# First version: fused graph aggregation and top-2 mixture-of-experts layer with on-chip routing, row dispatch and hand-written semaphores

A Trainium2 kernel in raw Bass, reviewed for correctness before it was run.

## The reference

~~~python
import numpy as np
import jax
import jax.numpy as jnp
def _softmax(x, axis=-1):
    return jax.nn.softmax(x, axis=axis)
def _gelu(x):
    return jax.nn.gelu(x, approximate=True)
def _silu(x):
    return jax.nn.silu(x)
def _sigmoid(x):
    return jax.nn.sigmoid(x)
def _layernorm(x, axis=-1, eps=1e-05):
    m = jnp.mean(x, axis=axis, keepdims=True)
    v = jnp.var(x, axis=axis, keepdims=True)
    return (x - m) / jnp.sqrt(v + eps)
def _scatter_add(tgt, idx, src, axis=0):
    return tgt.at[idx].add(src)
def _segment_sum(src, seg, n):
    return jax.ops.segment_sum(src, seg, n)
kernel_name = 'mk_adj_ffn_d1_adj_r2_0ff995'
def setup_inputs(seed: int=0):
    np.random.seed(seed)
    _w = jnp.asarray
    def _rec_inputs():
        import jax
        import jax.numpy as jnp
        _gk = jax.random.key(seed)
        x = -0.0002928 + 1 * jax.random.normal(jax.random.fold_in(_gk, 1), (4096, 128), jnp.float32)
        _w = (1.0 + jnp.arange(4096, dtype=jnp.float32)) ** (-0.5)
        _w = _w / _w.mean()
        _pij = jnp.clip(0.00390625 * _w[:, None] * _w[None, :], 0.0, 1.0)
        _a = jax.random.uniform(jax.random.fold_in(_gk, 2), (4096, 4096)) < _pij
        _a = jnp.logical_or(_a, jnp.eye(4096, dtype=bool))
        _af = _a.astype(jnp.float32)
        _af = _af * jax.random.uniform(jax.random.fold_in(_gk, 3), (4096, 4096), jnp.float32, 0.05, 6.10351e-05)
        adj = _af
        return (x, adj)
    x, adj = _rec_inputs()
    def _L0_gnn_setup():
        import jax, jax.numpy as jnp
        import numpy as np
        N_NODES = 8192
        D_FEAT = 128
        key = jax.random.key(seed)
        k1, k2, k3 = jax.random.split(key, 3)
        x = jax.random.normal(k1, (N_NODES, D_FEAT), dtype=jnp.float32)
        adj_matrix = jax.random.uniform(k2, (N_NODES, N_NODES), dtype=jnp.float32) / N_NODES
        W = jax.random.normal(k3, (D_FEAT, D_FEAT), dtype=jnp.float32) / np.sqrt(D_FEAT)
        b = jnp.zeros((D_FEAT,), dtype=jnp.float32)
        return {'x': x, 'adj_matrix': adj_matrix, 'W': W, 'b': b}
    _L0_gnn_all = _L0_gnn_setup()
    _L0_gnn_in = {k: v for k, v in _L0_gnn_all.items() if k in ('W', 'b')}
    del _L0_gnn_all
    def _L0_ffn_setup():
        import jax, jax.numpy as jnp
        import numpy as np
        D_IN, D_HID, D_OUT = (128, 256, 128)
        N_EXPERTS, TOP_K = (64, 2)
        B, S = (8, 2048)
        key = jax.random.key(seed)
        ks = jax.random.split(key, 8)
        scale_in = 1.0 / np.sqrt(D_IN)
        scale_hid = 1.0 / np.sqrt(D_HID)
        return {'x': jax.random.normal(ks[0], (B, S, D_IN), dtype=jnp.float32), 'Wr': jax.random.uniform(ks[1], (D_IN, N_EXPERTS), jnp.float32, -scale_in, scale_in), 'br': jax.random.uniform(ks[2], (N_EXPERTS,), jnp.float32, -scale_in, scale_in), 'W1': jax.random.uniform(ks[3], (N_EXPERTS, D_IN, D_HID), jnp.float32, -scale_in, scale_in), 'b1': jax.random.uniform(ks[4], (N_EXPERTS, D_HID), jnp.float32, -scale_in, scale_in), 'W2': jax.random.uniform(ks[5], (N_EXPERTS, D_HID, D_OUT), jnp.float32, -scale_hid, scale_hid), 'b2': jax.random.uniform(ks[6], (N_EXPERTS, D_OUT), jnp.float32, -scale_hid, scale_hid)}
    _L0_ffn_all = _L0_ffn_setup()
    _L0_ffn_in = {k: v for k, v in _L0_ffn_all.items() if k in ('Wr', 'br', 'W1', 'b1', 'W2', 'b2')}
    del _L0_ffn_all
    return {'x': x, 'adj': adj, 'L0_gnn_W': _L0_gnn_in['W'], 'L0_gnn_b': _L0_gnn_in['b'], 'L0_ffn_Wr': _L0_ffn_in['Wr'], 'L0_ffn_br': _L0_ffn_in['br'], 'L0_ffn_W1': _L0_ffn_in['W1'], 'L0_ffn_b1': _L0_ffn_in['b1'], 'L0_ffn_W2': _L0_ffn_in['W2'], 'L0_ffn_b2': _L0_ffn_in['b2']}
def reference(x, adj, L0_gnn_W, L0_gnn_b, L0_ffn_Wr, L0_ffn_br, L0_ffn_W1, L0_ffn_b1, L0_ffn_W2, L0_ffn_b2):
    import jax
    import jax.numpy as jnp
    def _L0_gnn_ref(x, adj_matrix, W, b):
        import jax, jax.numpy as jnp
        import numpy as np
        N_NODES = 8192
        D_FEAT = 128
        h = jnp.einsum('nd,ed->ne', x, W) + b
        return jnp.matmul(adj_matrix, h)
    def _L0_ffn_ref(x, Wr, br, W1, b1, W2, b2):
        import jax, jax.numpy as jnp
        import numpy as np
        D_IN, D_HID, D_OUT = (128, 256, 128)
        N_EXPERTS, TOP_K = (64, 2)
        B, S = (8, 2048)
        Bx, Sx, D = x.shape
        xf = x.reshape(-1, D)
        T = xf.shape[0]
        E = Wr.shape[1]
        logits = xf @ Wr + br
        topk_logits, topk_idx = jax.lax.top_k(logits, TOP_K)
        gates = jax.nn.softmax(topk_logits, axis=1)
        combine = jnp.zeros((T, E), xf.dtype).at[jnp.arange(T)[:, None], topk_idx].add(gates)
        out = jnp.zeros((T, W2.shape[-1]), xf.dtype)
        for e in range(E):
            h = jax.nn.relu(xf @ W1[e] + b1[e])
            y = h @ W2[e] + b2[e]
            out = out + combine[:, e:e + 1] * y
        return out.reshape(Bx, Sx, -1)
    x = x + _L0_gnn_ref(_layernorm(x, axis=-1), adj, L0_gnn_W, L0_gnn_b)
    x = x + _L0_ffn_ref(_layernorm(x, axis=-1)[None], L0_ffn_Wr, L0_ffn_br, L0_ffn_W1, L0_ffn_b1, L0_ffn_W2, L0_ffn_b2)[0]
    return x
_drawn_inputs = setup_inputs
def setup_inputs(seed=0):
    import zlib
    import numpy as np
    out = dict(_drawn_inputs(seed))
    spreads = {'L0_gnn_b': (0.0, 0.1)}
    factors = {'L0_ffn_b1': 3.983}
    for name, (base, spread) in spreads.items():
        noise = np.random.default_rng([zlib.crc32(name.encode()), seed]).standard_normal(out[name].shape)
        drawn = base * np.exp(spread * noise) if base else spread * noise
        out[name] = jnp.asarray(drawn.astype(out[name].dtype))
    for name, factor in factors.items():
        out[name] = (out[name] * factor).astype(out[name].dtype)
    return out
~~~

## The kernel

A first version; none has passed the check yet.

The kernel keeps x and the projected features resident in SBUF and streams the transposed adjacency through eight slots. While the next chunk accumulates on TensorE, it normalises, routes and counts the current one. Each chosen (token, k) pair receives a row in 128-row blocks that are opened per expert as chunks arrive, and is scattered to DRAM with its gate and return address. The 128 blocks then run with the weights of their own expert only, and the scaled results are scattered back and added. The second bias goes in through a small matmul of the combine weights.

~~~python
import concourse.bass as bass
from concourse import mybir
from contextlib import ExitStack
P = 128
N = 4096
D = 128
HID = 256
E = 64
K = 2
EPS = 1e-5
R_STEPS = 36
TILES = N // P
TPC = 4
CHUNK = TPC * P
CHUNKS = N // CHUNK
SLOTS = 8
CPS = TILES // SLOTS
GROUP = 8
BLOCKS = (N * K + E * (P - 1)) // P + 1
TURN = 8
PAIR = 2
ROWS = BLOCKS * P
RW = D + 2
WCOLS = HID + HID // P * D + HID // P
C_ID, C_TRI, C_IOTA, C_DEST, C_BLK = 0, P, 2 * P, 2 * P + E, 2 * P + E + K * TILES
C_COLS = C_BLK + 1
TURNS = BLOCKS // TURN
assert BLOCKS == 128 and BLOCKS % TURN == 0
def gnn_moe(nc, x, adj_t, w_t, b, w_router, b_router, w_experts, b2, consts, out):
    F32, BF16 = mybir.dt.float32, mybir.dt.bfloat16
    I32, U32 = mybir.dt.int32, mybir.dt.uint32
    ALU, ACT, AX = mybir.AluOpType, mybir.ActivationFunctionType, mybir.AxisListType
    rows_dram = nc.dram_tensor("dispatched_rows", [ROWS, RW], F32)
    pair_out = nc.dram_tensor("pair_out", [K * N, D], F32)
    with ExitStack() as ctx:
        def sb(name, shape, dt=F32):
            return ctx.enter_context(nc.sbuf_tensor(name, shape, dt))
        def ps(name, shape=(P, 512)):
            return ctx.enter_context(nc.psum_tensor(name, list(shape), F32))
        def sem(name):
            return ctx.enter_context(nc.semaphore(name))
        cst = sb("cst", [P, C_COLS])
        ident = cst[:, C_ID:C_ID + P]
        iota_e = cst[:, C_IOTA:C_IOTA + E]
        block_start = cst[:, C_BLK:C_BLK + 1]
        tri = sb("tri", [P, P], BF16)
        ones = sb("ones", [P, P], BF16)
        eps = sb("eps", [P, 1])
        spare = sb("spare", [1, 1])
        wt = sb("wt", [P, D])
        b_bc = sb("b_bc", [P, D])
        wr = sb("wr", [P, E])
        br_bc = sb("br_bc", [P, E])
        b2_sb = sb("b2_sb", [2 * E, 2, D])
        zeros = sb("zeros", [P, 16 * RW])
        x_sb = sb("x_sb", [P, TILES, D])
        h_sb = sb("h_sb", [P, TILES, D])
        adj_sb = sb("adj_sb", [P, SLOTS, CPS, CHUNK])
        xn_t = sb("xn_t", [P, 2, P])
        h_stats = sb("h_stats", [P, TILES, 6])
        h_mv = sb("h_mv", [P, TILES, 2])
        h_rstd = sb("h_rstd", [P, TILES])
        h_sd = sb("h_sd", [P, TILES])
        agg_t = sb("agg_t", [P, CHUNK])
        stats = sb("stats", [P, TPC, 6])
        mv = sb("mv", [P, TPC, 2])
        sd = sb("sd", [P, TPC])
        rstd = sb("rstd", [P, TPC])
        xln = sb("xln", [P, TPC, D])
        xln_t = sb("xln_t", [P, CHUNK])
        logits = sb("logits", [P, TPC, E])
        top = sb("top", [P, TPC, 8])
        top_at = sb("top_at", [P, TPC, 8], U32)
        top_f = sb("top_f", [P, K, TPC])
        gap = sb("gap", [P, TPC])
        ex = sb("ex", [P, TPC])
        exp1 = sb("exp1", [P, TPC])
        gates = sb("gates", [P, K, TPC])
        onehot = sb("onehot", [P, K, TPC, E])
        chosen = sb("chosen", [P, TPC, E], BF16)
        weighted = sb("weighted", [P, K, TPC, E])
        combine = sb("combine", [P, TPC, E])
        combine_t = sb("combine_t", [P, CHUNK // 2])
        rank = sb("rank", [P, TPC, E])
        slot_a = sb("slot_a", [P, TPC, E])
        slot_b = sb("slot_b", [P, TPC, E])
        slot_c = sb("slot_c", [P, TPC, E])
        slot_k = sb("slot_k", [P, K, TPC])
        slot_of = sb("slot_of", [P, CHUNKS, K, TPC], U32)
        count = sb("count", [P, E])
        count_n = sb("count_n", [P, E])
        room = sb("room", [P, E])
        room_n = sb("room_n", [P, E])
        room_i = sb("room_i", [P, 2, E], I32)
        added = sb("added", [P, E])
        ends = sb("ends", [P, E])
        given = sb("given", [P, 1])
        shift = sb("shift", [P, E])
        shift_n = sb("shift_n", [P, E])
        shift_d = sb("shift_d", [P, E])
        opened = sb("opened", [P, E])
        zero_e = sb("zero_e", [P, E])
        le = sb("le", [P, E])
        le_n = sb("le_n", [P, 1])
        le_m = sb("le_m", [P, 1])
        expert_of = sb("expert_of", [P, 1])
        expert_row = sb("expert_row", [1, BLOCKS], I32)
        rows_sb = sb("rows_sb", [P, CHUNKS, K, TPC, RW])
        xb = sb("xb", [P, TURN // PAIR, PAIR, RW])
        wb = sb("wb", [P, TURN, WCOLS])
        xb_t = sb("xb_t", [P, 2, P])
        hid_t = sb("hid_t", [P, 2, HID // P, P])
        y_sb = sb("y_sb", [P, TURN, D])
        y_to = sb("y_to", [P, TURN], U32)
        pairs_sb = adj_sb[:, :, :, :].rearrange("p s c n -> p (s c n)")[:, 0:K * TILES * D].rearrange(
            "p (k t d) -> p k t d", k=K, d=D)
        acc = [ps(f"acc{i}") for i in range(2)]
        bank = [ps(f"bank{i}") for i in range(6)]
        agg_ps, xlnt_ps, logit_ps, rank_ps, combt_ps, bias_ps = bank
        consts_in, gnn_w_in, router_w_in = sem("consts_in"), sem("gnn_w_in"), sem("router_w_in")
        x_in = [sem(f"x_in{g}") for g in range(TILES // GROUP)]
        small_ready = sem("small_ready")
        adj_in = [sem(f"adj_in{s}") for s in range(SLOTS)]
        adj_used = sem("adj_used")
        b2_zeroed, zeros_set, rows_zeroed = sem("b2_zeroed"), sem("zeros_set"), sem("rows_zeroed")
        h_step, h_var, h_sqrt, xn_ready = sem("h_step"), sem("h_var"), sem("h_sqrt"), sem("xn_ready")
        xnt_done, xnt_copied, h_done, h_ready = sem("xnt_done"), sem("xnt_copied"), sem("h_done"), sem("h_ready")
        agg_copied, agg_back = sem("agg_copied"), sem("agg_back")
        r_step, var_ready, sd_ready = sem("r_step"), sem("var_ready"), sem("sd_ready")
        xln_ready, xlnt_done, xlnt_copied = sem("xln_ready"), sem("xlnt_done"), sem("xlnt_copied")
        logits_done, gap_ready, ex_ready = sem("logits_done"), sem("gap_ready"), sem("ex_ready")
        chosen_ready, rank_done, combine_ready = sem("chosen_ready"), sem("rank_done"), sem("combine_ready")
        combt_done, combt_copied, bias_done = sem("combt_done"), sem("combt_copied"), sem("bias_done")
        bias_added, rows_copied, slots_ready, gates_set = (
            sem("bias_added"), sem("rows_copied"), sem("slots_ready"), sem("gates_set"))
        dispatched = sem("dispatched")
        experts_turned, experts_known = sem("experts_turned"), sem("experts_known")
        xb_in = [sem(f"xb_in{s}") for s in range(TURN // PAIR)]
        xb_free = sem("xb_free")
        wb_in = [sem(f"wb_in{s}") for s in range(TURN)]
        xbt_done, xbt_copied, hid_done, hid_ready = sem("xbt_done"), sem("xbt_copied"), sem("hid_done"), sem("hid_ready")
        y_done, y_ready = sem("y_done"), sem("y_ready")
        y_out = [sem(f"y_out{s}") for s in range(TURN)]
        pairs_in = [sem(f"pairs_in{i}") for i in range(CHUNKS)]
        f_step, out_ready, stored = sem("f_step"), sem("out_ready"), sem("stored")
        block = ctx.enter_context(nc.Block())
        @block.sync
        def _(sp):
            xv = x.rearrange("(t p) d -> p t d", p=P)
            sp.dma_start(cst[:, :], consts).then_inc(consts_in, 16)
            for g in range(TILES // GROUP):
                sp.dma_start(x_sb[:, g * GROUP:(g + 1) * GROUP, :], xv[:, g * GROUP:(g + 1) * GROUP, :]).then_inc(x_in[g], 16)
                if g == 0:
                    sp.dma_start(wt[:, :], w_t).then_inc(gnn_w_in, 16)
                    sp.dma_start(b_bc[:, :], b.rearrange("(o d) -> o d", o=1).to_broadcast([P, D])).then_inc(gnn_w_in, 16)
            for s in range(SLOTS):
                sp.dma_start(adj_sb[:, s, :, :], adj_t[0, :, s * CPS:(s + 1) * CPS, :]).then_inc(adj_in[s], 16)
            sp.dma_start(wr[:, :], w_router).then_inc(router_w_in, 16)
            sp.dma_start(br_bc[:, :], b_router.rearrange("(o d) -> o d", o=1).to_broadcast([P, E])).then_inc(router_w_in, 16)
            sp.wait_ge(b2_zeroed, 1)
            for half in range(2):
                sp.dma_start(b2_sb[half * E:(half + 1) * E, half, :], b2).then_inc(router_w_in, 16)
            rows_z = rows_dram.ap().rearrange("(z p r) c -> z p (r c)", p=P, r=16)
            def load_chunk(j, zero_part):
                for s in range(SLOTS):
                    sp.wait_ge(adj_used, (j - 1) * SLOTS + s + 1)
                    sp.dma_start(adj_sb[:, s, :, :], adj_t[bass.ds(j, 1), :, s * CPS:(s + 1) * CPS, :].rearrange(
                        "o p c n -> p (o c) n")).then_inc(adj_in[s], 16)
                    if zero_part is not None and s % 2 == 1 and s < 7:
                        z = zero_part * 3 + s // 2
                        if z < rows_z.shape[0]:
                            if z == 0:
                                sp.wait_ge(zeros_set, 1)
                            sp.dma_start(rows_z[z], zeros[:, :]).then_inc(rows_zeroed, 16)
            for j in range(1, 4):
                load_chunk(j, j - 1)
            with sp.Fori(4, CHUNKS) as j:
                load_chunk(j, None)
            sp.wait_ge(dispatched, 16 * CHUNKS * K * TPC)
            sp.wait_ge(experts_known, 1)
            rows_v = rows_dram.ap().rearrange("(l u p) c -> l p u c", u=PAIR, p=P)
            def load_turn(i):
                for m in range(TURN):
                    n = TURN * i + m
                    first = isinstance(i, int)
                    if m % PAIR == 0:
                        if not first:
                            sp.wait_ge(xb_free, (TURN // PAIR) * (i - 1) + m // PAIR + 1)
                        sp.dma_start(xb[:, m // PAIR, :, :], rows_v[bass.ds((TURN // PAIR) * i + m // PAIR, 1), :, :, :].rearrange(
                            "o p u c -> p (o u) c")).then_inc(xb_in[m // PAIR], 16)
                    e = sp.value_load(expert_row[0:1, bass.ds(n, 1)], min_val=0, max_val=E - 1)
                    if not first:
                        sp.wait_ge(y_done, n - TURN + 1)
                    sp.dma_start(wb[:, m, :], w_experts[bass.ds(e, 1), :, :].rearrange("o p c -> p (o c)")).then_inc(wb_in[m], 16)
            load_turn(0)
            with sp.Fori(1, TURNS) as i:
                load_turn(i)
            for m in range(TURN):
                sp.wait_ge(y_out[m], 16 * TURNS)
            pv = pair_out.ap().rearrange("(k t p) d -> p k t d", k=K, p=P)
            for c in range(CHUNKS):
                ts = slice(c * TPC, (c + 1) * TPC)
                for k in range(K):
                    sp.dma_start(pairs_sb[:, k, ts, :], pv[:, k, ts, :]).then_inc(pairs_in[c], 16)
            ov = out.rearrange("(t p) d -> p t d", p=P)
            for c in range(CHUNKS):
                ts = slice(c * TPC, (c + 1) * TPC)
                sp.wait_ge(out_ready, c + 1)
                sp.dma_start(ov[:, ts, :], x_sb[:, ts, :]).then_inc(stored, 16)
            sp.wait_ge(stored, 16 * CHUNKS)
        @block.gpsimd
        def _(pool):
            pool.memset(b2_sb[:, :, :], 0.0).then_inc(b2_zeroed, 1)
            pool.memset(zeros[:, :], 0.0).then_inc(zeros_set, 1)
            pool.wait_ge(rows_zeroed, 16 * 8)
            for j in range(CHUNKS):
                pool.wait_ge(slots_ready, j + 1)
                pool.wait_ge(gates_set, j + 1)
                pool.wait_ge(rows_copied, j + 1)
                for k in range(K):
                    for q in range(TPC):
                        pool.indirect_dma_start(
                            out=rows_dram[:, :], out_offset=bass.IndirectOffsetOnAxis(ap=slot_of[:, j, k, q:q + 1], axis=0),
                            in_=rows_sb[:, j, k, q, :], in_offset=None, bounds_check=ROWS - 1,
                            oob_is_err=False).then_inc(dispatched, 16)
            for n in range(BLOCKS):
                m = n % TURN
                pool.wait_ge(y_ready, n + 1)
                pool.indirect_dma_start(
                    out=pair_out[:, :], out_offset=bass.IndirectOffsetOnAxis(ap=y_to[:, m:m + 1], axis=0),
                    in_=y_sb[:, m, :], in_offset=None, bounds_check=K * N - 1, oob_is_err=False).then_inc(y_out[m], 16)
        @block.scalar
        def _(act):
            act.wait_ge(small_ready, 1)
            for c in range(TILES):
                if c % GROUP == 0:
                    g = c // GROUP
                    gs = slice(g * GROUP, (g + 1) * GROUP)
                    act.wait_ge(h_var, g + 1)
                    act.activation(h_sd[:, gs], h_mv[:, gs, 1], ACT.Sqrt, bias=eps[:, 0:1]).then_inc(h_sqrt, 1)
                act.wait_ge(xnt_done, c + 1)
                if c >= 2:
                    act.wait_ge(h_done, c - 1)
                act.copy(xn_t[:, c % 2, :], bank[c % 2][:, 0:P]).then_inc(xnt_copied, 1)
            def chunk(j, par):
                act.wait_ge(adj_used, SLOTS * (j + 1))
                act.copy(agg_t[:, :], acc[par][:, :]).then_inc(agg_copied, 1)
                act.wait_ge(var_ready, j + 1)
                act.activation(sd[:, :], mv[:, :, 1], ACT.Sqrt, bias=eps[:, 0:1]).then_inc(sd_ready, 1)
                act.wait_ge(xlnt_done, j + 1)
                act.copy(xln_t[:, :], xlnt_ps[:, :]).then_inc(xlnt_copied, 1)
                act.copy(rows_sb[:, bass.ds(j, 1), 0, :, 0:D], xln[:, :, :].rearrange("p (o q) d -> p o q d", o=1))
                act.copy(rows_sb[:, bass.ds(j, 1), 1, :, 0:D], xln[:, :, :].rearrange("p (o q) d -> p o q d", o=1)).then_inc(rows_copied, 1)
                act.wait_ge(gap_ready, j + 1)
                act.activation(ex[:, :], gap[:, :], ACT.Exp).then_inc(ex_ready, 1)
                act.wait_ge(combt_done, j + 1)
                act.copy(combine_t[:, :], combt_ps[:, 0:CHUNK // 2]).then_inc(combt_copied, 1)
            with act.Fori(0, CHUNKS // 2) as jj:
                for par in range(2):
                    chunk(2 * jj + par, par)
            def relu_turn(i):
                for m in range(TURN):
                    n = TURN * i + m
                    act.wait_ge(wb_in[m], 16 * (i + 1))
                    act.wait_ge(hid_done, n + 1)
                    if not isinstance(n, int) or n >= 2:
                        act.wait_ge(y_done, n - 1)
                    for f in range(HID // P):
                        last = act.activation(hid_t[:, m % 2, f, :], bank[2 + m % 2][:, f * P:(f + 1) * P], ACT.Relu,
                                              bias=wb[:, m, WCOLS - HID // P + f:WCOLS - HID // P + f + 1])
                    last.then_inc(hid_ready, 1)
            relu_turn(0)
            with act.Fori(1, TURNS) as i:
                relu_turn(i)
        @block.vector
        def _(dve):
            dve.wait_ge(consts_in, 16)
            dve.tensor_copy(tri[:, :], cst[:, C_TRI:C_TRI + P])
            dve.memset(ones[:, :], 1.0)
            dve.memset(eps[:, :], EPS).then_inc(small_ready, 1)
            for t in (count, room, shift, zero_e, expert_of, given):
                last = dve.memset(t[:, :], 0.0)
            for j in range(CHUNKS):
                last = dve.tensor_copy(rows_sb[:, j, :, :, D + 1], cst[:, C_DEST:C_DEST + K * TILES].rearrange(
                    "p (k j q) -> p k j q", k=K, q=TPC)[:, :, j, :])
            last.then_inc(small_ready, 1)
            steps = [0]
            def step(ins):
                steps[0] += 1
                ins.then_inc(h_step, 1)
            def settled():
                dve.wait_ge(h_step, steps[0])
            def h_tile_stats(c):
                step(dve.bn_stats(h_stats[:, c, :], x_sb[:, c, :]))
            def h_finish(c):
                dve.wait_ge(h_done, c + 1)
                dve.tensor_tensor(h_sb[:, c, :], bank[4 + c % 2][:, 0:D], b_bc[:, :], ALU.add).then_inc(h_ready, 1)
            for g in range(TILES // GROUP):
                dve.wait_ge(x_in[g], 16)
                if g == 1:
                    dve.wait_ge(gnn_w_in, 32)
                for i in range(GROUP):
                    h_tile_stats(g * GROUP + i)
                    if g:
                        h_finish((g - 1) * GROUP + i)
                settled()
                for i in range(GROUP):
                    last = dve.bn_aggr(h_mv[:, g * GROUP + i, :], h_stats[:, g * GROUP + i, :])
                last.then_inc(h_var, 1)
                dve.wait_ge(h_sqrt, g + 1)
                gs = slice(g * GROUP, (g + 1) * GROUP)
                step(dve.reciprocal(h_rstd[:, gs], h_sd[:, gs]))
                settled()
                for i in range(GROUP):
                    c = g * GROUP + i
                    dve.tensor_scalar(h_sb[:, c, :], x_sb[:, c, :], h_mv[:, c, 0:1], h_rstd[:, c:c + 1],
                                      ALU.subtract, ALU.mult).then_inc(xn_ready, 1)
            for c in range(TILES - GROUP, TILES):
                h_finish(c)
            dve.wait_ge(router_w_in, 4 * 16)
            with dve.Fori(0, CHUNKS) as j:
                done = [0]
                def rstep(ins):
                    done[0] += 1
                    ins.then_inc(r_step, 1)
                def rsettled():
                    dve.wait_ge(r_step, R_STEPS * j + done[0])
                def bc(t):
                    return t[:, :].rearrange("p (o e) -> p o e", o=1).to_broadcast([P, TPC, E])
                def carry_wait():
                    dve.tensor_copy(spare[0:1, 0:1], cst[0:1, 0:1])
                x1 = x_sb[:, bass.ds(TPC * j, TPC), :]
                dve.wait_ge(agg_back, j + 1)
                rstep(dve.tensor_tensor(x1, agg_ps[:, :].rearrange("p (q d) -> p q d", d=D), x1, ALU.add))
                rsettled()
                carry_wait()
                for q in range(TPC):
                    last = dve.bn_stats(stats[:, q, :], x_sb[:, bass.ds(TPC * j + q, 1), :])
                rstep(last)
                rsettled()
                carry_wait()
                for q in range(TPC):
                    last = dve.bn_aggr(mv[:, q, :], stats[:, q, :])
                last.then_inc(var_ready, 1)
                dve.wait_ge(sd_ready, j + 1)
                rstep(dve.reciprocal(rstd[:, :], sd[:, :]))
                rsettled()
                dve.wait_ge(rows_copied, j)
                for q in range(TPC):
                    last = dve.tensor_scalar(xln[:, q:q + 1, :], x_sb[:, bass.ds(TPC * j + q, 1), :], mv[:, q, 0:1],
                                             rstd[:, q:q + 1], ALU.subtract, ALU.mult)
                last.then_inc(xln_ready, 1)
                dve.wait_ge(logits_done, j + 1)
                rstep(dve.tensor_tensor(logits[:, :, :], logit_ps[:, 0:TPC * E].rearrange("p (q e) -> p q e", e=E),
                                        bc(br_bc), ALU.add))
                rsettled()
                carry_wait()
                for q in range(TPC):
                    last = dve.max(top[:, q, :], logits[:, q, :])
                rstep(last)
                rsettled()
                carry_wait()
                for q in range(TPC):
                    last = dve.max_index(top_at[:, q, :], top[:, q, :], logits[:, q, :])
                rstep(last)
                dve.tensor_tensor(gap[:, :], top[:, :, 1], top[:, :, 0], ALU.subtract).then_inc(gap_ready, 1)
                rsettled()
                rstep(dve.tensor_copy(top_f[:, :, :], top_at[:, :, 0:K].rearrange("p q k -> p k q")))
                rsettled()
                for k in range(K):
                    last = dve.tensor_tensor(
                        onehot[:, k, :, :], bc(iota_e),
                        top_f[:, k, :].rearrange("p (q o) -> p q o", o=1).to_broadcast([P, TPC, E]), ALU.is_equal)
                rstep(last)
                rsettled()
                dve.tensor_tensor(chosen[:, :, :], onehot[:, 0, :, :], onehot[:, 1, :, :], ALU.add).then_inc(chosen_ready, 1)
                dve.wait_ge(ex_ready, j + 1)
                rstep(dve.tensor_scalar_add(exp1[:, :], ex[:, :], 1.0))
                rsettled()
                rstep(dve.reciprocal(gates[:, 0, :], exp1[:, :]))
                rsettled()
                rstep(dve.tensor_tensor(gates[:, 1, :], ex[:, :], gates[:, 0, :], ALU.mult))
                rsettled()
                dve.tensor_copy(rows_sb[:, bass.ds(j, 1), :, :, D], gates[:, :, :].rearrange(
                    "p (o k) q -> p o k q", o=1)).then_inc(gates_set, 1)
                for k in range(K):
                    last = dve.tensor_tensor(
                        weighted[:, k, :, :], onehot[:, k, :, :],
                        gates[:, k, :].rearrange("p (q o) -> p q o", o=1).to_broadcast([P, TPC, E]), ALU.mult)
                rstep(last)
                rsettled()
                dve.tensor_tensor(combine[:, :, :], weighted[:, 0, :, :], weighted[:, 1, :, :], ALU.add).then_inc(combine_ready, 1)
                dve.wait_ge(rank_done, j + 1)
                rstep(dve.tensor_tensor(rank[:, :, :], rank_ps[:, 0:TPC * E].rearrange("p (q e) -> p q e", e=E), bc(count), ALU.add))
                rstep(dve.tensor_tensor(count_n[:, :], rank_ps[:, TPC * E:(TPC + 1) * E], count[:, :], ALU.add))
                rsettled()
                rstep(dve.tensor_copy(count[:, :], count_n[:, :]))
                rstep(dve.tensor_scalar_add(room_i[:, 0, :], count_n[:, :], float(P - 1)))
                rsettled()
                rstep(dve.tensor_scalar(room_i[:, 1, :], room_i[:, 0, :], -P, None, ALU.bitwise_and))
                rsettled()
                rstep(dve.tensor_copy(room_n[:, :], room_i[:, 1, :]))
                rstep(dve.tensor_tensor(slot_a[:, :, :], rank[:, :, :], bc(room), ALU.is_ge))
                rsettled()
                rstep(dve.tensor_tensor(added[:, :], room_n[:, :], room[:, :], ALU.subtract))
                rsettled()
                rstep(dve.tensor_tensor_scan(ends[:, :], added[:, :], zero_e[:, :], given[:, 0:1], ALU.add, ALU.add))
                rsettled()
                rstep(dve.tensor_tensor(shift_n[:, :], ends[:, :], room_n[:, :], ALU.subtract))
                rstep(dve.tensor_copy(given[:, :], ends[:, E - 1:E]))
                rstep(dve.tensor_copy(room[:, :], room_n[:, :]))
                rsettled()
                rstep(dve.tensor_tensor(shift_d[:, :], shift_n[:, :], shift[:, :], ALU.subtract))
                rsettled()
                rstep(dve.tensor_tensor(slot_b[:, :, :], slot_a[:, :, :], bc(shift_d), ALU.mult))
                rstep(dve.tensor_tensor(slot_c[:, :, :], rank[:, :, :], bc(shift), ALU.add))
                rsettled()
                rstep(dve.tensor_tensor(rank[:, :, :], slot_c[:, :, :], slot_b[:, :, :], ALU.add))
                rsettled()
                for k in range(K):
                    last = dve.tensor_tensor(weighted[:, k, :, :], onehot[:, k, :, :], rank[:, :, :], ALU.mult)
                rstep(last)
                rsettled()
                rstep(dve.reduce_sum(slot_k[:, :, :], weighted[:, :, :, :], axis=AX.X))
                rsettled()
                dve.tensor_copy(slot_of[:, bass.ds(j, 1), :, :], slot_k[:, :, :].rearrange(
                    "p (o k) q -> p o k q", o=1)).then_inc(slots_ready, 1)
                rstep(dve.scalar_tensor_tensor(opened[:, :], added[:, :], 0.0, shift_d[:, :], ALU.is_gt, ALU.mult))
                rsettled()
                rstep(dve.tensor_tensor(shift_n[:, :], opened[:, :], shift[:, :], ALU.add))
                rsettled()
                rstep(dve.tensor_copy(shift[:, :], shift_n[:, :]))
                rstep(dve.tensor_scalar(le[:, :], ends[:, :], block_start, 0.0, ALU.is_le, ALU.add, accum_out=le_n[:, :]))
                rsettled()
                rstep(dve.scalar_tensor_tensor(le_m[:, :], le_n[:, :], float(E), le_n[:, :], ALU.is_lt, ALU.mult))
                rsettled()
                rstep(dve.tensor_tensor(expert_of[:, :], expert_of[:, :], le_m[:, :], ALU.add))
                dve.wait_ge(bias_done, j + 1)
                dve.tensor_tensor(x1, bias_ps[:, :].rearrange("p (q d) -> p q d", d=D), x1, ALU.add).then_inc(bias_added, 1)
                rsettled()
                assert done[0] == R_STEPS, done[0]
            dve.wait_ge(r_step, R_STEPS * CHUNKS)
            dve.wait_ge(experts_turned, 1)
            dve.tensor_copy(expert_row[0:1, :], logit_ps[0:1, 0:BLOCKS]).then_inc(experts_known, 1)
            def copy_t(n, m):
                dve.wait_ge(xbt_done, n + 1)
                if not isinstance(n, int) or n >= 2:
                    dve.wait_ge(hid_done, n - 1)
                dve.tensor_copy(xb_t[:, m % 2, :], bank[m % 2][:, 0:P]).then_inc(xbt_copied, 1)
            def scale_turn(i, first, last):
                for m in range(TURN):
                    n = TURN * i + m
                    if not last or m + 2 < TURN:
                        copy_t(n + 2, m)
                    if m % PAIR == 0:
                        dve.wait_ge(xb_in[m // PAIR], 16 * (i + 1))
                        if not first:
                            for u in range(PAIR):
                                dve.wait_ge(y_out[m + u], 16 * i)
                        dve.tensor_scalar(y_to[:, m:m + PAIR], xb[:, m // PAIR, :, D + 1], -1.0, float(K * N), ALU.mult, ALU.add)
                    dve.wait_ge(y_done, n + 1)
                    dve.tensor_scalar(y_sb[:, m, :], bank[4 + m % 2][:, 0:D], xb[:, m // PAIR, m % PAIR, D:D + 1], None,
                                      ALU.mult).then_inc(y_ready, 1)
                    if m % PAIR == PAIR - 1:
                        dve.engine_nop().then_inc(xb_free, 1)
            copy_t(0, 0)
            copy_t(1, 1)
            scale_turn(0, True, False)
            with dve.Fori(1, TURNS - 1) as i:
                scale_turn(i, False, False)
            scale_turn(TURNS - 1, False, True)
            for c in range(CHUNKS):
                ts = slice(c * TPC, (c + 1) * TPC)
                dve.wait_ge(pairs_in[c], 16 * K)
                dve.tensor_tensor(x_sb[:, ts, :], x_sb[:, ts, :], pairs_sb[:, 0, ts, :], ALU.add).then_inc(f_step, 1)
                dve.wait_ge(f_step, c + 1)
                dve.tensor_tensor(x_sb[:, ts, :], x_sb[:, ts, :], pairs_sb[:, 1, ts, :], ALU.add).then_inc(out_ready, 1)
        @block.tensor
        def _(pe):
            def accumulate(s, bank_acc):
                for i in range(CPS):
                    c = s * CPS + i
                    last = pe.matmul(bank_acc[:, :], h_sb[:, c, :], adj_sb[:, s, i, :], start=(c == 0), stop=(c == TILES - 1))
                last.then_inc(adj_used, 1)
            pe.wait_ge(consts_in, 16)
            for c in range(TILES + 3):
                if c == 0:
                    pe.wait_ge(gnn_w_in, 32)
                if 1 <= c <= TILES:
                    t = c - 1
                    pe.wait_ge(xnt_copied, t + 1)
                    if t >= 2:
                        pe.wait_ge(h_ready, t - 1)
                    pe.matmul(bank[4 + t % 2][:, 0:D], xn_t[:, t % 2, :], wt[:, :], start=True, stop=True).then_inc(h_done, 1)
                if c >= 3:
                    t = c - 3
                    pe.wait_ge(h_ready, t + 1)
                    if t % CPS == 0:
                        pe.wait_ge(adj_in[t // CPS], 16)
                    last = pe.matmul(acc[0][:, :], h_sb[:, t, :], adj_sb[:, t // CPS, t % CPS, :], start=(t == 0), stop=(t == TILES - 1))
                    if t % CPS == CPS - 1:
                        last.then_inc(adj_used, 1)
                if c < TILES:
                    pe.wait_ge(xn_ready, c + 1)
                    pe.transpose(bank[c % 2][:, 0:P], h_sb[:, c, :], ident).then_inc(xnt_done, 1)
            def back(j):
                pe.wait_ge(agg_copied, j + 1)
                for q in range(TPC):
                    last = pe.transpose(agg_ps[:, q * P:(q + 1) * P], agg_t[:, q * P:(q + 1) * P], ident)
                last.then_inc(agg_back, 1)
            def turn_rows(j):
                pe.wait_ge(xln_ready, j + 1)
                for q in range(TPC):
                    last = pe.transpose(xlnt_ps[:, q * P:(q + 1) * P], xln[:, q, :], ident)
                last.then_inc(xlnt_done, 1)
            def route(j):
                pe.wait_ge(xlnt_copied, j + 1)
                for q in range(TPC):
                    last = pe.matmul(logit_ps[:, q * E:(q + 1) * E], xln_t[:, q * P:(q + 1) * P], wr[:, :], start=True, stop=True)
                last.then_inc(logits_done, 1)
            def count_ranks(j):
                pe.wait_ge(chosen_ready, j + 1)
                for q in range(TPC + 1):
                    for r in range(min(q + 1, TPC)):
                        last = pe.matmul(rank_ps[:, q * E:(q + 1) * E], (tri if r == q else ones)[:, :], chosen[:, r, :],
                                         start=(r == 0), stop=(r == min(q, TPC - 1)))
                last.then_inc(rank_done, 1)
            def turn_combine(j):
                pe.wait_ge(combine_ready, j + 1)
                for h in range(TPC // 2):
                    last = pe.transpose(combt_ps[:, h * P:(h + 1) * P], combine[:, 2 * h:2 * h + 2, :].rearrange(
                        "p q e -> p (q e)"), ident)
                last.then_inc(combt_done, 1)
            def second_bias(j):
                pe.wait_ge(combt_copied, j + 1)
                for h in range(TPC // 2):
                    last = pe.matmul(bias_ps[:, 2 * h * D:2 * (h + 1) * D], combine_t[:, h * P:(h + 1) * P],
                                     b2_sb[:, :, :].rearrange("p h d -> p (h d)"), start=True, stop=True)
                last.then_inc(bias_done, 1)
            pieces = {0: back, 2: turn_rows, 3: route, 5: count_ranks, 6: turn_combine, 7: second_bias}
            def chunk(j, par):
                for s in range(SLOTS):
                    pe.wait_ge(adj_in[s], 16 * (j + 1))
                    accumulate(s, acc[par])
                    if s in pieces:
                        pieces[s](j - 1)
            pe.wait_ge(router_w_in, 4 * 16)
            pe.wait_ge(small_ready, 2)
            with pe.Fori(0, (CHUNKS - 2) // 2) as jj:
                chunk(2 * jj + 1, 1)
                chunk(2 * jj + 2, 0)
            chunk(CHUNKS - 1, 1)
            for s in sorted(pieces):
                pieces[s](CHUNKS - 1)
            pe.wait_ge(r_step, R_STEPS * CHUNKS)
            pe.matmul(logit_ps[0:1, 0:BLOCKS], expert_of[:, 0:1], ident, start=True, stop=True).then_inc(experts_turned, 1)
            def turn_block(i, m):
                n = TURN * i + m
                if m % PAIR == 0:
                    pe.wait_ge(xb_in[m // PAIR], 16 * (i + 1))
                pe.transpose(bank[m % 2][:, 0:P], xb[:, m // PAIR, m % PAIR, 0:D], ident).then_inc(xbt_done, 1)
            def first_layer(i, m):
                n = TURN * i + m
                pe.wait_ge(wb_in[m], 16 * (i + 1))
                pe.wait_ge(xbt_copied, n + 1)
                for f in range(HID // P):
                    last = pe.matmul(bank[2 + m % 2][:, f * P:(f + 1) * P], wb[:, m, f * P:(f + 1) * P], xb_t[:, m % 2, :],
                                     start=True, stop=True)
                last.then_inc(hid_done, 1)
            def second_layer(i, m):
                n = TURN * i + m
                pe.wait_ge(hid_ready, n + 1)
                if not isinstance(n, int) or n >= 2:
                    pe.wait_ge(y_ready, n - 1)
                for f in range(HID // P):
                    last = pe.matmul(bank[4 + m % 2][:, 0:D], hid_t[:, m % 2, f, :], wb[:, m, HID + f * D:HID + (f + 1) * D],
                                     start=(f == 0), stop=(f == HID // P - 1))
                last.then_inc(y_done, 1)
            def expert_turn(i, last):
                for m in range(TURN):
                    if not last or m + 2 < TURN:
                        turn_block(i + (m + 2) // TURN, (m + 2) % TURN)
                    if not last or m + 1 < TURN:
                        first_layer(i + (m + 1) // TURN, (m + 1) % TURN)
                    second_layer(i, m)
            pe.wait_ge(experts_known, 1)
            turn_block(0, 0)
            turn_block(0, 1)
            first_layer(0, 0)
            expert_turn(0, False)
            with pe.Fori(1, TURNS - 1) as i:
                expert_turn(i, False)
            expert_turn(TURNS - 1, True)
def kernel(x, adj, L0_gnn_W, L0_gnn_b, L0_ffn_Wr, L0_ffn_br, L0_ffn_W1, L0_ffn_b1, L0_ffn_W2, L0_ffn_b2):
    import numpy as np
    import concourse.bacc as bacc
    from concourse.bass_utils import run_bass_kernel_spmd
    adj_t = np.asarray(adj).reshape(CHUNKS, CHUNK, TILES, P).transpose(0, 3, 2, 1)
    w1 = np.asarray(L0_ffn_W1)
    w2 = np.asarray(L0_ffn_W2).reshape(E, HID // P, P, D).transpose(0, 2, 1, 3).reshape(E, P, HID // P * D)
    b1 = np.asarray(L0_ffn_b1).reshape(E, HID // P, P).transpose(0, 2, 1)
    consts = np.zeros((P, C_COLS), np.float32)
    consts[:, C_ID:C_ID + P] = np.eye(P)
    consts[:, C_TRI:C_TRI + P] = np.triu(np.ones((P, P)), 1)
    consts[:, C_IOTA:C_IOTA + E] = np.arange(E)
    consts[:, C_DEST:C_BLK] = K * N - (np.arange(K * TILES)[None, :] * P + np.arange(P)[:, None])
    consts[:, C_BLK] = np.arange(P) * P
    ins = {
        "x": x, "adj_t": adj_t, "w_t": np.asarray(L0_gnn_W).T, "b": L0_gnn_b, "w_router": L0_ffn_Wr,
        "b_router": L0_ffn_br, "w_experts": np.concatenate([w1, w2, b1], axis=2), "b2": L0_ffn_b2, "consts": consts,
    }
    ins = {name: np.ascontiguousarray(a) for name, a in ins.items()}
    nc = bacc.Bacc("TRN2", target_bir_lowering=False, num_devices=1)
    F32 = mybir.dt.float32
    args = {name: nc.dram_tensor(name, a.shape, F32, kind="ExternalInput").ap() for name, a in ins.items()}
    out = nc.dram_tensor("out", [N, D], F32, kind="ExternalOutput").ap()
    gnn_moe(nc, **args, out=out)
    r = run_bass_kernel_spmd(nc, [ins], core_ids=[0])
    return r.results[0]["out"]
~~~

## The check

The check is the build for the chip, then a run in the instruction-level simulator with its race detector on. The run must end, and the outputs must be finite and agree with the reference within bounds. The ways it can end:

A. it passes
B. a data race: two accesses to the same memory (SBUF, PSUM or DRAM) that nothing orders, a PSUM bank conflict among them
C. a semaphore race: a wait that different increments can meet, or an increment or clear that is not ordered with a wait and can change what the wait sees
D. deadlock or hang: instructions wait on each other for ever, whether the build finds the cycle, the simulator stops, or the run times out
E. NaN or inf turns up in an output or on the way
F. wrong values: finite, but they differ from the reference by more than the check allows
G. a read of memory that was never written or still holds another tile's data, or an access out of bounds
H. the build refuses the kernel: no space, an operand or instruction that the hardware rules do not allow, or a check of the builder such as low-precision accumulation
I. the chip stops the program with an error

## The review, before the run

**Prologue.**
- `xn_t` has two slots. ACT waits `h_done >= c - 1` before it reuses one, and PE waits `xnt_copied >= t + 1` before it reads.
- Banks 4 and 5 are protected by `h_ready >= t - 1`. Banks 0 and 1 are protected because iteration c has already waited for copy c-1.
- The group boundary is the deadlock candidate. At c=8 PE issues matmul 7 before it waits for `xn_ready >= 9`. DVE's `h_finish(7)` therefore gets its `h_done >= 8` and can go on to group 1.

**Chunk loop.**
- `acc[par]` is reused two chunks later, after `back(j-1)` has waited for `agg_copied`.
- Slot s of `adj_sb` is reloaded at `adj_used >= (j-1)*SLOTS+s+1`. PE adds eight per chunk, so the count matches.
- The single buffers `agg_t`, `xln`, `xln_t`, `chosen`, `combine` and `combine_t` are each rewritten only after a wait that follows their last reader. For example, `xln` is guarded by `rows_copied >= j`, and ACT reaches that copy only after `xlnt_done`.
- Nothing waits on `bias_added`. `second_bias(j)` still follows `combine_ready` of chunk j, which DVE issues after its bias add of chunk j-1.
- The last bias add lies outside `r_step`, but `experts_known` follows it in DVE order and PE waits for that.
- The `rstep` calls number exactly 36. Every DVE read of a fresh DVE result has `rsettled()` or a cross-engine wait before it.

**PSUM.** There are eight full banks. The five `rank_ps` groups share one bank but run one after another, so no `start` clears an open partial sum. Every bank that the expert loop uses passes to it from the chunk loop behind `experts_known`.

**Routing arithmetic.**
- `triu(…, 1)` used as lhsT counts earlier tokens, and group q=4 gives the chunk total.
- New ranks lie in `[room, room_n)` and map to `rank + ends - room_n`. Older ranks keep `shift`.
- Blocks total at most 127, against 128 available. Values stay below 2^24, so fp32 is exact.
- `le_n` is 0 for blocks opened earlier and 64 for blocks not yet opened, which `le_m` removes. Each block therefore receives its expert once.

**Dispatch.**
- Eight zeroing DMAs cover 16384 rows, matching `16 * 8`. The 64 scatters match `16 * CHUNKS * K * TPC`.
- A padded row has dest 0, so `y_to` is 8192. That is over the bound 8191 and is skipped. Every row of `pair_out` is written once, so no unwritten row is loaded.

**Expert loop.**
- `turn_block(n+2)` follows `first_layer(n)`, which waited for `xbt_copied`.
- `hid_t` is guarded by `y_done >= n-1`, and `xb_t` by `hid_done`.
- `wb` is guarded by `y_done >= n-7`. ACT's bias read is finished by then.
- `y_sb` and `y_to` are guarded by `y_out >= 16*i`, with one scatter per semaphore in flight.
- `xb` is released by `engine_nop().then_inc(xb_free, 1)`, which must complete behind the scaling that reads the gate. The Trainium skill's VectorE page says an ENGINE_NOP does reach the engine.
- PE needs pair 0 of turn i+1 at step 8i+6. SP can load it once blocks 8i and 8i+1 are scaled, so there is no cycle.

**DMA semaphores.** Those shared by several transfers in flight at once (`router_w_in` 64, `gnn_w_in` 32, `rows_zeroed`, `dispatched`, `pairs_in`, `stored`) are only awaited at their full total.

**Space and numerics.** SBUF comes to about 193 KiB per partition, under the roughly 208 KiB usable. About 90 semaphores are used. The data path is fp32, and bf16 carries only 0 and 1 into fp32 PSUM. A near tie between second and third logit could flip a route, but a gap near 1e-6 is unlikely over 4096 tokens.

**Least trusted places.**
- Several scatters are in flight at once on `rows_dram` and on `pair_out`. Their rows are disjoint, so this is safe if the detector tracks actual rows. It would be flagged if the detector took `out=rows_dram[:, :]` whole.
- Some builder forms are uncertain: the `-P` immediate of `bitwise_and`, `bn_stats` on a `[P, 1, D]` input, and merging a size-1 dimension in `"o p c n -> p (o c) n"`.

None of these is shown to be wrong, and every ordering suspicion was closed by a wait.

Chances: A 0.64, B 0.10, C 0.03, D 0.04, E 0.01, F 0.06, G 0.03, H 0.08, I 0.01.

Forecast: A

## The result

The version passed the check.

## Why

No other try and no run with a part left out is shown. The pass says that the build accepted every form and that the detector found nothing unordered. It also says that the outputs agreed. The reasons below are read from the code, and every slip named is not run.

**`h_sb` holds two things in turn.** It carries the normalised rows, then the projected rows, at the same index. `h_finish` overwrites a tile only after `dve.wait_ge(h_done, c + 1)`. That matmul consumed a copy made after the transpose had read the tile. A finish placed before that wait could overwrite rows still being transposed.

**`pairs_sb` lies over `adj_sb`.** The view takes 8192 of the 16384 floats per partition. SP reloads it only after `sp.wait_ge(y_out[m], 16 * TURNS)`. That chain runs through `y_ready` and `y_done` to PE work issued after the last accumulation. Loading without the `y_out` wait could read result rows not yet scattered. The adjacency reads are already finished by then, because SP waited for `experts_known` before the expert loop and PE feeds that signal after its last accumulation.

**The 36-step counter.** `rsettled()` waits for `R_STEPS * j + done[0]`, and `assert done[0] == R_STEPS, done[0]` ties the constant to the code. With CHUNKS = 8 the final wait is for 288. The last bias add is outside that counter. Its read of `bias_ps` comes before `experts_known` in DVE order, and PE waits for that before it reuses the bank.

**Slots and experts.** A new rank in `[room, room_n)` gets `rank + ends - room_n`, and an old rank keeps `shift`. `opened` changes `shift` only where `added` is positive. `le_m` drops the value 64 that unopened blocks give. Without it those blocks would add 64 per chunk and leave the range that `value_load` allows.

**Padding rows.** Eight zeroing DMAs are counted by `pool.wait_ge(rows_zeroed, 16 * 8)` before any scatter. A zero row's stored address 0 becomes 8192, and `bounds_check=K * N - 1` skips it. Storing the pair index directly would send padding to pair 0.

**Scatters in flight together.** Sixty-four target `rows_dram` under one semaphore, which is awaited only at `16 * CHUNKS * K * TPC`, that is 1024. Their rows are disjoint by the slot arithmetic. The 128 into `pair_out` use eight semaphores. DVE waits `y_out[m + u]` at `16 * i` before it reuses `y_to` and `y_sb`.

**The expert pipeline.** PE needs the next turn's first pair at step 8i+6, while `xb_free` for it comes after block 8i+1. The next turn's first weight slot waits for `y_done` at 8i+1, which is block 8i. No cycle forms. The release `dve.engine_nop().then_inc(xb_free, 1)` must complete behind the gate reads. The Trainium skill's page "VectorE: DVE Perf Modes" says an ENGINE_NOP reaches the engine. Its page "PSUM — Partial Sum Buffer" warns that a plain nop's increment can fire while earlier engine work is in flight.

**Not settled.** The result does not show whether the detector separates scatters by row or passes them for another reason. It does not show whether `carry_wait()` is needed. It does not show how near any logit tie came to flipping a route.

## On a chip

The Trainium skill's page "ScalarE: Activation LUTs" measures `Exp` and `Sqrt` as inexact. `Sqrt` feeds the normalisation ahead of the logits, so a close second and third logit could route differently from the reference. From the code, `y_to` is announced only by a later DVE instruction's `y_ready`, and `xb` is released by an `engine_nop`. Nothing shown confirms either ordering on silicon.

## The review in hindsight

The forecast was right. It rested largely on counting semaphores over whole loops instead of trusting names. The line "PE needs pair 0 of turn i+1 at step 8i+6. SP can load it once blocks 8i and 8i+1 are scaled, so there is no cycle" closed one possible deadlock, and the prologue bullet on the group boundary closed the one the review named as the candidate. The count of exactly 36 `rstep` calls agreed with the code's assert, so each `rsettled()` waits for the right total across chunks.

The review also noticed that nothing waits on `bias_added`, and it found the indirect orders that replace such a wait.

There are two real gaps. It never mentions that `pairs_sb` is a view of `adj_sb`, so that reuse was not closed by any quoted line. It also passes over `h_sb` being overwritten in place, although it covers the banks and copies around it. Both turn out safe through `y_out` and `h_done`, but a verdict that "every ordering suspicion was closed" should have included them.

The doubts it kept were the scatters over whole DRAM tensors, the `-P` immediate, the `[P, 1, D]` input and the merged size-1 dimension. The build and the detector accepted all of them.

## What to carry to other kernels

In a kernel with hand-written semaphores, list every buffer that is a view of another or is rewritten in place, and name the wait that separates its two lives. Where a release signal has no natural carrier, do not put it on a sequencer-only nop while earlier engine work can still be in flight: the nop does not signal that work's completion. A drain waits for the engine to go idle; whether an engine nop is enough on a chip is not shown by this pass. When several DMAs in flight share a semaphore, wait only for their full total. Where padded rows go through a scatter, check that the address made from a zero row falls outside the bound.
